# A change to a kernel

A Trainium2 kernel in raw Bass. Each change is traced through the code before it is run; then its result is given, and at the end why.

## The inputs

From the reference program:

~~~python
kernel_name = 'mk_sandwich_d2_jaxref_r4_0d4db4'
~~~

The reference program's inputs, by name, type and shape:

~~~text
L0_attn_x: float32 [2, 2048, 256]
L0_attn_rms1_w: float32 [256]
L0_attn_rms2_w: float32 [256]
L0_attn_W_in: float32 [1024, 256]
L0_attn_conv_w: float32 [512, 1, 4]
L0_attn_conv_b: float32 [512]
L0_attn_W_xproj: float32 [96, 512]
L0_attn_W_dt: float32 [512, 64]
L0_attn_b_dt: float32 [512]
L0_attn_A_log: float32 [512, 16]
L0_attn_D_skip: float32 [512]
L0_attn_W_out: float32 [256, 512]
L0_attn_W_router: float32 [8, 256]
L0_attn_gate_w: float32 [8, 512, 256]
L0_attn_up_w: float32 [8, 512, 256]
L0_attn_down_w: float32 [8, 256, 512]
L0_ffn_W_r: float32 [256, 256]
L0_ffn_W_k: float32 [256, 256]
L0_ffn_W_v: float32 [256, 256]
L0_ffn_mu_r: float32 [256]
L0_ffn_mu_k: float32 [256]
L1_attn_w_qkv: float32 [768, 256]
L1_attn_b_qkv: float32 [768]
L1_attn_w_o: float32 [256, 256]
L1_attn_b_o: float32 [256]
L1_ffn_ln1_weight: float32 [256]
L1_ffn_ln1_bias: float32 [256]
L1_ffn_ln2_weight: float32 [256]
L1_ffn_ln2_bias: float32 [256]
L1_ffn_qkv_weight: float32 [384, 256]
L1_ffn_proj_weight: float32 [256, 256]
L1_ffn_router_weight: float32 [8, 256]
L1_ffn_moe_w1: float32 [8, 256, 512]
L1_ffn_moe_w2: float32 [8, 512, 256]
~~~

## The kernel

This version passes the check below. Parts that the changes do not touch are left out, as marked.

~~~python
import concourse.bass as bass
from concourse import mybir
from contextlib import ExitStack
fp32 = mybir.dt.float32
bf16 = mybir.dt.bfloat16
i32 = mybir.dt.int32
u32 = mybir.dt.uint32
ALU = mybir.AluOpType
ACT = mybir.ActivationFunctionType
AX = mybir.AxisListType
P = 128
D = 256
# ... lines 13 to 16 left out
ED = 512
EC = ED // P
NS = 16
# ... lines 20 to 23 left out
NB = L // T
# ... lines 25 to 32 left out
def lin(unit, per, off):
    a, b, i = unit
    return per * b + off if i is None else i * (per * a) + (per * b + off)
class Link:
    def __init__(self, eng, sem, base=0, pad=None):
        self.eng, self.sem, self.n, self.base, self.pad = eng, sem, 0, base, pad
# ... lines 39 to 54 left out
    def sem(self, name):
        s = self.nc.alloc_semaphore(name=f"{self.tag}_{name}")
        self.sems.append(s)
        return s
# ... lines 59 to 91 left out
            pool.affine_select(out=per.ident[:], in_=per.ident[:], compare_op=ALU.not_equal, fill=1.0,
                               base=0, pattern=[[-1, P]], channel_multiplier=1).then_inc(s, 1)
            pool.memset(per.MU[:], 0.0).then_inc(s, 1)
            pool.memset(per.zero2[:], 0.0).then_inc(s, 1)
            pool.wait_ge(s, 4)
def mamba_phase(nc, io, per):
    H, LG, R2, ident = per.H, per.LG, per.R2, per.ident
    NBUF = 4
    with ExitStack() as ctx:
        m = Mem(nc, ctx, "a", per.sems)
        w_z = m.sb("w_z", [P, DC, ED])
        w_x = m.sb("w_x", [P, KC, DC, ED])
        w_proj = m.sb("w_proj", [P, EC, R + 2 * NS])
        w_dt = m.sb("w_dt", [R, ED])
        w_out = m.sb("w_out", [P, EC, D])
        w_router = m.sb("w_router", [P, DC, E])
        rms1 = m.sb("rms1", [P, DC])
        conv_b = m.sb("conv_b", [P, EC])
        b_dt = m.sb("b_dt", [P, EC])
        d_skip = m.sb("d_skip", [P, EC])
        a_log = m.sb("a_log", [P, EC, NS])
        a_neg = m.sb("a_neg", [P, EC, NS])
        diag_d = m.sb("diag_d", [P, EC, P])
        halfneg = m.sb("halfneg", [P, TJ, 2])
        xl = m.sb("xl", [P, TJ, D])
        mv = m.sb("mv", [P, TJ, 2])
        st = m.sb("st", [P, TJ, 6])
        pad = m.sb("pad", [P, 8])
        pv = m.sb("pv", [P, TJ, 2])
        neg = m.sb("neg", [P, TJ])
        pw = m.sb("pw", [P, TJ, 2])
        nb = m.sb("nb", [P, TJ, 2])
        st2 = m.sb("st2", [P, TJ, 6])
        mv2 = m.sb("mv2", [P, TJ, 2])
        ms = m.sb("ms", [P, TJ])
        eps_rms = m.sb("eps_rms", [P, TJ])
        shared = m.sb("shared", [P, DC * T])
        hn = shared[:].rearrange("p (a d) -> p a d", d=D)
        x1 = hn
        dbc = m.sb("dbc", [R + 2 * NS, T])
        hT = m.sb("hT", [P, DC, KC - 1 + T])
        halo = [m.sb(f"halo{s}", [P, DC, KC - 1]) for s in range(2)]
        xc = [m.sb(f"xc{s}", [P, EC, T]) for s in range(2)]
        z = [m.sb(f"z{s}", [P, EC, T]) for s in range(2)]
        delta = [m.sb(f"delta{s}", [P, EC, T]) for s in range(2)]
        u = [m.sb(f"u{s}", [P, EC, T]) for s in range(2)]
        b_bc = m.sb("b_bc", [P, NBUF, T])
        c_tok = [m.sb(f"c_tok{s}", [P, TJ, NS]) for s in range(2)]
        hs = [m.sb(f"hs{k}", [P, EC, T]) for k in range(NBUF)]
        carry = m.sb("carry", [P, 2, EC, NS])
        acc = [m.sb(f"acc{s}", [P, TJ, ED]) for s in range(2)]
# ... lines 143 to 149 stand in the diff
        hT_ps = [m.ps(f"h_ps{k}", [P, ED]) for k in range(2)]
        fx = m.ps("fx", [P, T])
        fy = m.ps("fy", [P, T])
        s_w = m.sem("weights")
        s_wm = m.sem("conv_weights")
        s_wx = m.sem("tap_weights")
        s_x = m.sem("x_loaded")
        s_rows = m.sem("rows_normed")
        s_rst = m.sem("rows_stored")
        s_const = m.sem("constants")
        s_prep = m.sem("prepared")
        s_mv = m.sem("moments")
        s_pv = m.sem("variance")
        s_rt = m.sem("rstd")
        s_pw = m.sem("shift")
        s_mv2 = m.sem("moments2")
        s_ms = m.sem("meansq")
        s_rr = m.sem("rms")
        s_hn = m.sem("hn")
        s_xn = m.sem("layer_norm")
        s_halo = m.sem("halo")
        s_full = {"X": m.sem("x_task_full"), "Y": m.sem("y_task_full")}
        s_free = {"X": m.sem("x_task_free"), "Y": m.sem("y_task_free")}
        s_zc = m.sem("z_silu")
        s_xc = m.sem("xc")
        s_bst = m.sem("b_rows_stored")
        s_bl = [m.sem(f"b_loaded{k}") for k in range(NBUF)]
        s_sp = m.sem("softplus_parts")
        s_q = m.sem("softplus_rounded")
        s_fix = m.sem("softplus_fix")
        s_sub = m.sem("softplus_fixed")
        s_ln = m.sem("ln")
        s_delta = m.sem("delta")
        s_u = m.sem("u")
        s_da = m.sem("dA")
        s_dbx = m.sem("dBx")
        s_scan = m.sem("scan")
# ... lines 187 to 193 stand in the diff
        s_x1 = m.sem("x1")
        s_yl = m.sem("last_y")
        s_yg = m.sem("last_y_gated")
        s_h1 = m.sem("x1_copied")
        s_d = m.sem("dve_chain")
        s_a = m.sem("act_chain")
        s_p = m.sem("pool_chain")
        EARLY = {1: ["y0"], 2: ["y3"], 3: ["f0", "f1"], 4: ["xc0.2"], 5: ["xc1.1"], 6: ["xc2.0"], 7: ["xc2.3"], 8: ["xc3.2"],
                 11: ["d2", "d3"], 12: ["z1"], 13: ["g0"]}
        LATE = {1: ["y1", "y2"], 2: ["o0"], 3: ["xc0.0", "xc0.1"], 4: ["xc0.3", "xc1.0"], 5: ["xc1.2", "xc1.3"],
                6: ["xc2.1", "xc2.2"], 7: ["xc3.0", "xc3.1"], 8: ["xc3.3", "o1"], 9: ["dt"], 10: ["d0", "d1"],
                11: ["ct", "z0"], 12: ["z2"], 13: ["g1", "z3"], 14: ["r"]}
        MID_ACT = {3: ["f0", "f1"], 6: ["xc1"], 7: ["xc2"], 10: ["dt"], 11: ["d2", "d3", "exp"], 12: ["z0", "z1"],
                   13: ["z2", "g0"], 14: ["z3"]}
        END_ACT = {4: ["xc0"], 8: ["silus"], 9: ["x1"], 10: ["d0", "d1"], 11: ["round", "ct"], 12: ["ln"], 13: ["g1"]}
        ON_X = ("y1", "y3", "f0", "xc0", "xc2", "o1", "d0", "d2", "ct", "z1", "z3", "g0")
        FRONT = ["f0", "f1", "xc0", "xc1", "xc2", "xc3", "dt", "d0", "d1", "d2", "d3", "ct", "z0", "z1", "z2", "z3"]
        def side(name):
            return "X" if name.split(".")[0] in ON_X else "Y"
        def first_parts(names, b):
            return [t.split(".")[0] for t in names if side(t) == b and ("." not in t or t.endswith(".0"))]
        SEQ = {b: [t for n in range(NS) for t in first_parts(EARLY.get(n, []) + LATE.get(n, []), b)] for b in "XY"}
# ... lines 216 to 223 stand in the diff
            if U is None:
                return FSEQ[b].index(name) + 1
            return lin(U, len(SEQ[b]), len(FSEQ[b]) + SEQ[b].index(name) + 1)
        def h2T_of(s):
            return acc[s][:, 0:DC, :]
        def loaded(U, n):
            return lin(U, 16 * (NS // NBUF), 16 * (n // NBUF + 1))
        def turned(U, n, j):
            return lin(U, NS * TJ, TJ * n + j + 1 + TURNED)
        def summed_count(U, n, j):
# ... lines 234 to 241 stand in the diff
        def slot(n, c):
            return SLOT[(n * EC + c) % (NS * EC)]
        def last_scan(n, c):
            g = n * EC + c - 1
            while SLOT[g % (NS * EC)] != slot(n, c):
                g -= 1
            return g
        def piled(U, n, j):
            return lin(U, NS * NPL, NPL * (n + 1) + PILED.index(j) + 1)
        ROWS = R + 2 * NS
        N_WEIGHTS = 16 * 11
        N_PREP = 1 + EC + 9
        PER_D = 2 * (2 + 2)
        SCANNED, TURNED, KEPT = EC, 8, 2 * NS
        def unit(i, hf):
            return (2, hf, i)
        def after(U):
            return (U[0], U[1] + 1, U[2])
        def before(U):
            return (U[0], U[1] - 1, U[2])
        block = ctx.enter_context(nc.Block())
        @block.sync
        def _(sp):
            xv = io["L0_attn_x"].rearrange("b (j p) d -> p (b j) d", p=P)
            sp.dma_start(xl[:], xv[:, 0:TJ, :]).then_inc(s_x, 16)
            sp.dma_start(w_m, io["w_in"][:, :, 0:ED]).then_inc(s_wm, 16)
            sp.dma_start(taps[:], io["conv_w"]).then_inc(s_wm, 16)
            for t, n in ((rms1, "rms1"), (conv_b, "conv_b"), (w_proj, "w_proj0"), (w_dt, "w_dt"), (b_dt, "b_dt"),
                         (a_log, "a_log"), (d_skip, "d_skip"), (w_out, "w_out"), (per.rms2, "rms2"), (w_router, "w_router0")):
                sp.dma_start(t[:], io[n]).then_inc(s_w, 16)
            sp.dma_start(w_z[:], io["w_in"][:, :, ED:]).then_inc(s_w, 16)
            rv = io["norm_rows"].rearrange("(t p) d -> p t d", p=P)
            sp.sem_inc(s_rst, 16)
            def store_b(s, q):
                rows = slice(q * NS // 2, (q + 1) * NS // 2)
                sp.dma_start(io["b_rows"][s, rows, :], dbc[R + q * NS // 2:R + (q + 1) * NS // 2, :]).then_inc(s_bst, 16)
            def load_b(n, s):
                sp.dma_start(b_bc[:, n % NBUF, :], io["b_rows"][s, n:n + 1, :].broadcast_to([P, T])).then_inc(s_bl[n % NBUF], 16)
            sp.wait_ge(s_free["Y"], FSEQ["Y"].index("dt") + 1)
            for q in range(2):
                store_b(0, q)
            sp.wait_ge(s_bst, 32)
            for n in range(NBUF):
                load_b(n, 0)
            with sp.Fori(0, NB) as i:
                for hf in range(2):
                    U = unit(i, hf)
                    F = after(U)
                    for n in range(NS):
                        if n == 1:
                            t0 = i * TJ + (BT if hf == 0 else TJ)
                            sp.wait_ge(s_xn, lin(U, 1, 1))
                            sp.dma_start(xl[:], xv[:, bass.ds(t0, TJ), :]).then_inc(s_x, 16)
                        if n == NS - NBUF:
                            sp.wait_ge(s_free["Y"], count("dt", U))
                            store_b(1 - hf, 0)
                        if n == NS - 1:
                            tile0 = i * TJ + (BT - TJ if hf == 0 else 0)
                            sp.wait_ge(s_rows, lin(U, 1, 1))
                            sp.dma_start(rv[:, bass.ds(tile0, TJ), :], hn).then_inc(s_rst, 16)
                        sp.wait_ge(s_dbx, lin(U, 2 * NS, 2 * n + 2))
                        if n == NS - NBUF:
                            store_b(1 - hf, 1)
                            sp.wait_ge(s_bst, lin(F, 32, 32))
                        load_b((n + NBUF) % NS, hf if n + NBUF < NS else 1 - hf)
            for k in range(NBUF):
                sp.wait_ge(s_bl[k], 16 * (2 * NB * (NS // NBUF) + 1))
            sp.wait_ge(s_rows, 2 * NB + 1)
            sp.dma_start(rv[:, TILES - TJ:, :], hn).then_inc(s_rst, 16)
            sp.wait_ge(s_rst, 16 * (2 * NB + 2))
        @block.gpsimd
        def _(pool):
            pool.memset(halfneg[:], -0.5).then_inc(s_const, 1)
            pool.memset(eps_rms[:], EPS_RMS).then_inc(s_const, 1)
            pool.memset(z[1][:], 0.0).then_inc(s_prep, 1)
            pool.memset(acc[1][:], 0.0).then_inc(s_prep, 1)
# ... lines 318 to 324 stand in the diff
                pool.tensor_tensor(pw[:], pv[:], halfneg[:], ALU.pow).then_inc(s_rt, 1)
                pool.wait_ge(s_rt, lin(F, 1, 1))
                pool.tensor_tensor(nb[:], pw[:], neg[:].unsqueeze(2).broadcast_to([P, TJ, 2]), ALU.mult).then_inc(s_pw, 1)
            def front_u(F, s, q):
                half = slice(2 * q, 2 * q + 2)
                pool.wait_ge(s_delta, lin(F, 2, q + 1))
                pool.tensor_tensor(u[s][:, half, :], delta[s][:, half, :], xc[s][:, half, :], ALU.mult).then_inc(s_u, 1)
            def rms(tile0, nth):
                pool.wait_ge(s_mv2, nth(1))
                pool.tensor_tensor(ms[:], mv2[:, :, 0], mv2[:, :, 0], ALU.mult).then_inc(s_ms, 1)
                pool.wait_ge(s_ms, nth(3) + -2)
                pool.tensor_tensor(ms[:], ms[:], eps_rms[:], ALU.add).then_inc(s_ms, 1)
                pool.wait_ge(s_ms, nth(3) + -1)
                pool.tensor_tensor(ms[:], ms[:], mv2[:, :, 1], ALU.add).then_inc(s_ms, 1)
                pool.wait_ge(s_ms, nth(3))
                pool.tensor_tensor(R2[:, bass.ds(tile0, TJ)], ms[:], halfneg[:, :, 0], ALU.pow).then_inc(s_rr, 1)
            def product(U, n, q, s):
# ... lines 342 to 356 stand in the diff
            for q in range(2):
                front_u(F0, 0, q)
                if q == 0:
                    pool.wait_ge(s_bl[0], 16)
                pool.wait_ge(s_u, q + 1)
                product(F0, 0, q, 0)
            with pool.Fori(0, NB) as i:
                for hf in range(2):
                    U = unit(i, hf)
                    F = after(U)
                    tile0 = i * TJ + (BT - TJ if hf == 0 else 0)
                    for n in range(NS):
                        if n == 2:
                            front_power(F)
                        if n == NS - 1:
                            pool.wait_ge(s_u, lin(F, 2, 2))
                        pool.wait_ge(s_turn, lin(U, NS * TJ, TJ * (n - 1) + TURNED))
                        pool.wait_ge(s_carry, lin(U, NS, n - 1 + KEPT))
# ... lines 375 to 381 stand in the diff
                            pool.wait_ge(s_xc, lin(F, 1, 1))
                            pool.wait_ge(s_free[side("xc3")], count("xc3", U))
# ... lines 384 to 390 stand in the diff
            link = Link(act, s_a)
            def moments(F):
                act.wait_ge(s_mv, lin(F, 1, 1))
                act.activation(neg[:], mv[:, :, 0], ACT.Copy, scale=-1.0)
                act.activation(pv[:, :, 0], mv[:, :, 1], ACT.Copy, bias=EPS_LN)
                act.activation(pv[:, :, 1], mv[:, :, 1], ACT.Copy, scale=1.0 + EPS_RMS, bias=EPS_LN * EPS_RMS).then_inc(s_pv, 1)
            def norms(F):
                act.wait_ge(s_pw, lin(F, 1, 1))
                for j in range(TJ):
                    last = act.activation(hn[:, j, :], xl[:, j, :], ACT.Identity, scale=pw[:, j, 1:2], bias=nb[:, j, 1:2])
                last.then_inc(s_hn, 1)
            def layer_norms(U, tile0):
                act.wait_ge(s_pw, lin(U, 1, 1))
                for j in range(TJ):
                    last = act.activation(H[:, bass.ds(tile0 + j, 1), :].rearrange("p a d -> p (a d)"), xl[:, j, :],
                                          ACT.Identity, scale=pw[:, j, 0:1], bias=nb[:, j, 0:1])
                last.then_inc(s_xn, 1)
            def evac(name, U, F, s, silu=False):
                b = side(name)
                ps = fx if b == "X" else fy
                done = s_free[b]
                act.wait_ge(s_full[b], count(name, U))
                k = int(name[-1]) if name[-1].isdigit() else 0
                if name in ("f0", "f1"):
                    act.activation(hT[:, k, KC - 1:], ps[:], ACT.Copy, scale=rms1[:, k:k + 1]).then_inc(done, 1)
                    if name == "f1":
                        act.wait_ge(s_free["X"], count("f0", U))
                        act.wait_ge(s_free["Y"], count("f1", U))
                        act.activation(hT[:, :, 0:KC - 1], halo[s][:], ACT.Copy).then_inc(s_halo, 1)
                        act.wait_ge(s_halo, lin(F, 2, 1))
                        act.activation(halo[s][:], hT[:, :, T:], ACT.Copy).then_inc(s_halo, 1)
                elif name[:2] == "xc":
                    if silu:
                        act.activation(xc[s][:, k, :], ps[:], ACT.Silu, bias=conv_b[:, k:k + 1]).then_inc(done, 1)
                    else:
                        act.activation(xc[s][:, k, :], ps[:], ACT.Copy).then_inc(done, 1)
                elif name[0] == "z":
                    act.activation(z[s][:, k, :], ps[:], ACT.Copy).then_inc(done, 1)
                elif name == "dt":
                    if U is not None:
                        act.wait_ge(s_bst, lin(U, 32, 32))
                    act.activation(dbc[:], ps[0:R + 2 * NS, :], ACT.Copy).then_inc(done, 1)
                elif name[0] == "d":
                    act.activation(u[s][:, k, :], ps[:], ACT.Abs, bias=b_dt[:, k:k + 1]).then_inc(s_sp, 1)
                    act.activation(delta[s][:, k, :], ps[:], ACT.Relu, bias=b_dt[:, k:k + 1]).then_inc(done, 1)
                elif name == "ct":
                    act.activation(c_tok[s][:], ps[:, 0:TJ * ROWS].rearrange("p (a n) -> p a n", n=ROWS)[:, :, R + NS:],
                                   ACT.Copy).then_inc(done, 1)
                elif name in ("g0", "g1"):
                    act.activation(h2T_of(s)[:, k, :], ps[:], ACT.Copy, scale=per.rms2[:, k:k + 1]).then_inc(done, 1)
            def copy_x1(tile0):
                for j in range(TJ):
                    last = act.activation(x1[:, j, :], H[:, bass.ds(tile0 + j, 1), :].rearrange("p a d -> p (a d)"), ACT.Copy)
                last.then_inc(s_h1, 1)
            def norm_rows(tile0):
                for j in range(TJ):
                    last = act.activation(hn[:, j, :], H[:, bass.ds(tile0 + j, 1), :].rearrange("p a d -> p (a d)"), ACT.Copy,
                                          scale=R2[:, bass.ds(tile0 + j, 1)])
                last.then_inc(s_rows, 1)
            def silus(U, F, s):
                for name in ("z2", "z3"):
                    act.wait_ge(s_free[side(name)], count(name, before(U)))
                act.activation(z[1 - s][:], z[1 - s][:], ACT.Silu).then_inc(s_zc, 1)
                for c in range(EC - 1):
                    act.wait_ge(s_free[side(f"xc{c}")], count(f"xc{c}", U))
                    last = act.activation(xc[s][:, c, :], xc[s][:, c, :], ACT.Silu, bias=conv_b[:, c:c + 1])
                last.then_inc(s_xc, 1)
                evac("xc3", U, F, s, silu=True)
            def softplus_exp(F, s):
                act.wait_ge(s_sp, lin(F, EC + 1, EC))
                act.activation(u[s][:], u[s][:], ACT.Exp, scale=-1.0).then_inc(s_sp, 1)
            def softplus_round(F, s):
                act.wait_ge(s_sp, lin(F, EC + 1, EC + 1))
                act.activation(acc[s][:].rearrange("p a b -> p (a b)"), u[s][:].rearrange("p a b -> p (a b)"), ACT.Copy,
                               bias=1.0).then_inc(s_q, 1)
            def softplus_ln(F, s):
                act.wait_ge(s_fix, lin(F, 2, 2))
                act.activation(u[s][:], u[s][:], ACT.Ln, bias=1.0).then_inc(s_ln, 1)
            def factor(U, n, c, s):
                k = n % NS
                act.wait_ge(s_scan, lin(U, NS * EC, last_scan(n, c) + 1 + SCANNED))
                act.activation(dA[slot(n, c)][:], delta[s][:, c, :], ACT.Exp, scale=a_neg[:, c, k:k + 1]).then_inc(s_da, 1)
            def copy_sums(U, s):
                for k, j in enumerate(PILED):
                    act.wait_ge(s_sum, piled(U, 0, j))
                    act.activation(acc[s][:, j, :], sum_ps[k][:], ACT.Copy).then_inc(s_sumc, 1)
            def weighted(U, n, j, s):
                if j not in OFF:
                    return
                act.wait_ge(s_turn, turned(U, n, j))
# ... lines 481 to 494 stand in the diff
            norms(F0)
            act.wait_ge(s_w, N_WEIGHTS)
            act.wait_ge(s_prep, N_PREP - 1 - EC)
            act.sem_inc(s_zc, 1)
            act.sem_inc(s_part, NO)
            for name in FRONT:
                if name == "xc0":
                    link(act.activation(a_neg[:], a_log[:], ACT.Exp))
                    act.activation(a_neg[:], a_neg[:], ACT.Copy, scale=-1.0).then_inc(s_prep, 1)
                    for c in range(EC):
                        act.activation(diag_d[:, c, :], ident[:], ACT.Copy, scale=d_skip[:, c:c + 1]).then_inc(s_prep, 1)
                if name == "ct":
                    softplus_exp(F0, 0)
                    softplus_round(F0, 0)
                if name == "z0":
                    softplus_ln(F0, 0)
                    for c in range(RING):
                        act.wait_ge(s_delta, c // 2 + 1)
                        act.activation(dA[slot(0, c)][:], delta[0][:, c, :], ACT.Exp, scale=a_neg[:, c, 0:1]).then_inc(s_da, 1)
                evac(name, None, F0, 0, silu=True)
                if name == "xc3":
                    for b in "XY":
                        act.wait_ge(s_free[b], max(FSEQ[b].index(t) for t in ("xc2", "xc3") if t in FSEQ[b]) + 1)
                    act.sem_inc(s_xc, 1)
            for b in "XY":
                act.wait_ge(s_free[b], len(FSEQ[b]))
            with act.Fori(0, NB) as i:
                for hf in range(2):
                    U = unit(i, hf)
                    F = after(U)
                    tile0 = i * TJ + (BT - TJ if hf == 0 else 0)
                    def task(name):
                        if name == "exp":
                            softplus_exp(F, 1 - hf)
                        elif name == "round":
                            softplus_round(F, 1 - hf)
                        elif name == "ln":
                            softplus_ln(F, 1 - hf)
                        elif name == "x1":
                            copy_x1(tile0)
                        elif name == "silus":
                            silus(U, F, 1 - hf)
                        else:
                            evac(name, U, F, 1 - hf)
                    for n in range(NS):
                        here = hf if n else 1 - hf
# ... lines 541 to 558 stand in the diff
                        if n == 2:
# ... lines 560 to 566 stand in the diff
                            norms(F)
                        if n == 14:
                            norm_rows(tile0)
                        for name in END_ACT.get(n, []):
                            task(name)
            end = (0, 2 * NB, None)
            for j in OFF:
                weighted(end, 0, j, 1)
            copy_sums(end, 1)
            act.wait_ge(s_free["Y"], len(FSEQ["Y"]) + 2 * NB * len(SEQ["Y"]) + 2)
            act.wait_ge(s_rst, 16 * (2 * NB + 1))
            copy_x1(TILES - TJ)
            for name in ("g0", "g1"):
                k = int(name[-1])
                act.wait_ge(s_full["Y"], len(FSEQ["Y"]) + 2 * NB * len(SEQ["Y"]) + 3 + k)
                act.activation(h2T_of(1)[:, k, :], fy[:], ACT.Copy, scale=per.rms2[:, k:k + 1]).then_inc(s_free["Y"], 1)
            act.wait_ge(s_rr, 2 * NB + 1)
            norm_rows(TILES - TJ)
        @block.vector
        def _(dve):
            dve.memset(hs[NBUF - 1][:], 0.0).then_inc(s_prep, 1)
            link = Link(dve, s_d, 0, pad)
            def stats(F):
                dve.wait_ge(s_x, lin(F, 16, 16))
                for j in range(TJ):
                    last = dve.bn_stats(st[:, j, :], xl[:, j, :])
                link(last, padded=True)
                for j in range(TJ):
                    last = dve.bn_aggr(mv[:, j, :], st[:, j, :])
                last.then_inc(s_mv, 1)
            def flat(t, q):
                return t[:].rearrange("p a b -> p (a b)")[:, q * 2 * T:(q + 1) * 2 * T]
            def softplus_fix(F, s):
                dve.wait_ge(s_q, lin(F, 1, 1))
                for q in range(2):
                    dve.scalar_tensor_tensor(out=flat(acc[s], q), in0=flat(acc[s], q), scalar=-1.0, in1=flat(u[s], q),
                                             op0=ALU.add, op1=ALU.subtract).then_inc(s_fix, 1)
            def softplus_sub(F, s):
                for q in range(2):
                    dve.wait_ge(s_fix, lin(F, 2, q + 1))
                    dve.tensor_tensor(flat(delta[s], q), flat(delta[s], q), flat(acc[s], q), ALU.subtract).then_inc(s_sub, 1)
            def softplus_add(F, s):
                dve.wait_ge(s_ln, lin(F, 1, 1))
                for q in range(2):
                    dve.wait_ge(s_sub, lin(F, 2, q + 1))
                    dve.tensor_tensor(flat(delta[s], q), flat(delta[s], q), flat(u[s], q), ALU.add).then_inc(s_delta, 1)
            def gated(U, c, s):
                b = side(f"y{c}")
                dve.wait_ge(s_full[b], count(f"y{c}", U))
                if c == 0:
                    dve.wait_ge(s_zc, lin(U, 1, 1))
# ... lines 618 to 634 left out
            def summed(U, n, j, s):
                if j not in ON:
# ... lines 637 to 640 left out
                if k == 0:
                    if j == 0:
                        dve.wait_ge(s_free[side("ct")], count("ct", before(U)))
                    dve.tensor_scalar(acc[s][:, j, :], hT_ps[j % 2][:], weight, None, ALU.mult).then_inc(s_acc, 1)
                    return
                dve.wait_ge(s_acc, lin(U, NS * ND, ND * (n - 1) + ON.index(j) + 1 + ND))
                dve.scalar_tensor_tensor(out=acc[s][:, j, :], in0=hT_ps[j % 2][:], scalar=weight,
                                         in1=acc[s][:, j, :], op0=ALU.mult, op1=ALU.add).then_inc(s_acc, 1)
# ... lines 649 to 658 left out
            dve.sem_inc(s_scan, SCANNED)
            dve.sem_inc(s_acc, ND)
# ... lines 661 to 719 left out
            end = (0, 2 * NB, None)
            for j in ON:
                summed(end, 0, j, 1)
# ... lines 723 to 737 left out
        def _(pe):
            pe.sem_inc(s_turn, TURNED)
            def output(ps, c, s):
                pe.matmul(ps[:], diag_d[:, c, :], xc[s][:, c, :], start=True, stop=False)
                for j in range(TJ):
                    last = pe.matmul(ps[:, j * P:(j + 1) * P], acc[s][:, j, c * P:(c + 1) * P], ident[:],
                                     start=False, stop=j == TJ - 1)
                return last
            def run(name, U, F, s, ps, part_=None):
                k = int(name[-1]) if name[-1].isdigit() else 0
                if name in ("f0", "f1"):
                    pe.wait_ge(s_hn, lin(F, 1, 1))
                    for j in range(TJ):
                        last = pe.transpose(ps[:, j * P:(j + 1) * P], hn[:, j, k * P:(k + 1) * P], ident[:])
                elif name[:2] == "xc":
                    for q in range(KC) if part_ is None else (part_,):
                        for d in range(DC):
                            last = pe.matmul(ps[:], w_x[:, q, d, k * P:(k + 1) * P], hT[:, d, q:q + T],
                                             start=q == 0 and d == 0, stop=q == KC - 1 and d == DC - 1)
                elif name[0] == "z":
                    for d in range(DC):
                        last = pe.matmul(ps[:], w_z[:, d, k * P:(k + 1) * P], hT[:, d, KC - 1:], start=d == 0, stop=d == DC - 1)
                elif name == "dt":
                    pe.wait_ge(s_xc, lin(F, 1, 1))
                    for c in range(EC):
                        last = pe.matmul(ps[0:R + 2 * NS, :], w_proj[:, c, :], xc[s][:, c, :], start=c == 0, stop=c == EC - 1)
                elif name == "ct":
                    for j in range(TJ):
                        last = pe.transpose(ps[:, j * ROWS:(j + 1) * ROWS], dbc[:, j * P:(j + 1) * P], ident[0:ROWS, 0:ROWS])
                elif name[0] == "d":
                    last = pe.matmul(ps[:], w_dt[:, k * P:(k + 1) * P], dbc[0:R, :], start=True, stop=True)
                elif name[0] == "y":
                    last = output(ps, k, s)
                elif name in ("o0", "o1"):
                    for j in range(2):
                        for c in range(EC):
                            last = pe.matmul(ps[:, j * D:(j + 1) * D], z[s][:, c, (2 * k + j) * P:(2 * k + j + 1) * P],
                                             w_out[:, c, :], start=c == 0, stop=c == EC - 1)
                elif name in ("g0", "g1"):
                    for j in range(TJ):
                        last = pe.transpose(ps[:, j * P:(j + 1) * P], x1[:, j, k * P:(k + 1) * P], ident[:])
                elif name == "r":
                    for j in range(TJ):
                        for d in range(DC):
                            last = pe.matmul(ps[:, j * E:(j + 1) * E], h2T_of(s)[:, d, j * P:(j + 1) * P],
                                             w_router[:, d, :], start=d == 0, stop=d == DC - 1)
                return last
            def task(name, U, F, s):
                whole, _, part_ = name.partition(".")
                b = side(name)
                if part_ in ("", "0"):
                    if not (U is None and count(whole, U) == 1):
                        pe.wait_ge(s_free[b], count(whole, U) + -1)
                    if whole == "xc0":
                        pe.wait_ge(s_halo, lin(F, 2, 2))
                    if whole in ("d0", "ct"):
# ... lines 794 to 800 stand in the diff
                    if whole == "g0":
                        pe.wait_ge(s_h1, lin(U, 1, 1))
                    if whole == "r":
                        pe.wait_ge(s_free["X"], count("g0", U))
                last = run(whole, U, F, s, fx if b == "X" else fy, int(part_) if part_ else None)
                if part_ in ("", str(KC - 1)):
                    last.then_inc(s_full[b], 1)
            def turn(U, n, j):
                q, m_ = (j - 2, n) if j >= 2 else (j + 2, n - 1)
                if q in ON:
                    pe.wait_ge(s_acc, lin(U, NS * ND, ND * m_ + ON.index(q) + 1 + ND))
                else:
                    pe.wait_ge(s_part, lin(U, NS * NO, NO * m_ + OFF.index(q) + 1 + NO))
                if j == 0:
                    pe.wait_ge(s_scan, lin(U, NS * EC, n * EC + SCANNED))
                for c in range(EC):
                    last = pe.transpose(hT_ps[j % 2][:, c * P:(c + 1) * P], hs[(n - 1) % NBUF][:, c, j * P:(j + 1) * P], ident[:])
                last.then_inc(s_turn, 1)
            def pile(U, n, j):
                pe.wait_ge(s_part, part_count(U, n, j))
                if n == 1:
                    pe.wait_ge(s_sumc, lin(U, NPL, PILED.index(j) + 1))
                pe.matmul(sum_ps[PILED.index(j)][:], ident[:], part[:, j // 2, :], start=n == 1, stop=n == 0).then_inc(s_sum, 1)
            F0 = (0, 0, None)
            pe.wait_ge(s_w, N_WEIGHTS)
            pe.wait_ge(s_wx, 1)
            for name in FRONT:
                task(name, None, F0, 0)
            pe.wait_ge(s_prep, N_PREP)
            for k in range(NPL):
                pe.matmul(sum_ps[k][:], ident[:], z[1][:, 0, :], start=True, stop=False)
            with pe.Fori(0, NB) as i:
                for hf in range(2):
                    U = unit(i, hf)
                    F = after(U)
                    for n in range(NS):
                        turn(U, n, 0)
                        turn(U, n, 1)
                        if n != 1:
                            pile(U, n - 1, 3)
                        for name in EARLY.get(n, []):
# ... lines 842 to 847 stand in the diff
                            task(name, U, F, 1 - hf)
            end = (0, 2 * NB, None)
            for j in range(TJ):
# ... lines 851 to 859 stand in the diff
                output(last_y[c], c, 1).then_inc(s_yl, 1)
            pe.wait_ge(s_yg, EC)
            y_end = len(FSEQ["Y"]) + 2 * NB * len(SEQ["Y"])
            for q, name in enumerate(("o0", "o1", "g0", "g1", "r")):
                pe.wait_ge(s_free["Y"], y_end + q)
                if name == "g0":
                    pe.wait_ge(s_h1, 2 * NB + 1)
                run(name, None, F0, 1, fy).then_inc(s_full["Y"], 1)
def routing_phase(nc, io, per, tag, load_weights):
    LG = per.LG
    G = TILES * E
    CH = 4
    PT = PAIRS // CH
    with ExitStack() as ctx:
        m = Mem(nc, ctx, tag, per.sems)
        mx = m.sb("mx", [P, TILES])
        prob = m.sb("prob", [P, TILES, E])
        rsum = m.sb("rsum", [P, TILES])
        v8 = m.sb("v8", [P, TILES, 8])
        i8 = m.sb("i8", [P, TILES, 8], u32)
        idx = m.sb("idx", [P, TILES, 2])
        lane = m.sb("lane", [P, E])
        one_hot = [m.sb(f"one_hot{k}", [P, TILES, E]) for k in range(2)]
        picks = m.sb("picks", [P, TILES, E], bf16)
        before = m.sb("before", [P, P], bf16)
        ones = m.sb("ones", [P, P], bf16)
        onesf = m.sb("onesf", [P, TILES])
        upto = m.sb("upto", [P, E, TILES])
        pos = m.sb("pos", [P, TILES, E])
        cnt = m.sb("cnt", [P, E])
        cnt_i = m.sb("cnt_i", [P, E], i32)
        tiles_f = m.sb("tiles_f", [P, E])
        cum = m.sb("cum", [P, E])
        base = m.sb("base", [P, E])
        hit = m.sb("hit", [P, TILES, E])
        slot_f = m.sb("slot_f", [P, PAIRS])
        slot_i = m.sb("slot_i", [P, 2, PAIRS], i32)
        col = m.sb("col", [P, PAIRS], bf16)
        row = m.sb("row", [P, PAIRS], bf16)
        lanes = m.sb("lanes", [P, P], bf16)
        number = m.sb("number", [P, PAIRS], bf16)
        part = m.sb("part", [P, 1])
        in_row = m.sb("in_row", [P, PAIRS, P], bf16)
        in_col = m.sb("in_col", [P, PAIRS, NP], bf16)
        marks = m.sb("marks", [P, PAIRS, 2, NP], bf16)
        who = m.sb("who", [P, NP])
        none = m.sb("none", [P, NP])
        whose = m.sb("whose", [P, NP])
        step_i = m.sb("step_i", [1, NP])
        plan_f = m.sb("plan_f", [1, NP])
        rank_ps = m.ps("rank", [P, G])
# ... lines 911 to 929 left out
        def _(pool):
# ... lines 931 to 937 left out
            pool.iota(part[:], pattern=[[0, 1]], base=0, channel_multiplier=1, allow_small_or_imprecise_dtypes=True).then_inc(s_c, 1)
# ... lines 939 to 943 left out
        def _(act):
# ... lines 945 to 947 left out
            for q in range(CH):
                t = slice(q * PT, (q + 1) * PT)
                act.wait_ge(s_col, q + 1)
                act.activation(marks[:, t, 0, :], in_col[:, t, :], ACT.Copy, scale=part[:, 0:1]).then_inc(s_lane, 1)
# ... lines 952 to 1242 left out
    def add(self, dve, link, U, s, t0, old=None):
        x = self.x
        dve.wait_ge(self.s_sc, lin(U, 1, 1))
        dve.tensor_tensor(x[:, bass.ds(t0, TJ), :], x[:, bass.ds(t0, TJ), :] if old is None else old, self.r[s][:],
                          ALU.add).then_inc(self.s_x, 1)
        dve.wait_ge(self.s_x, lin(U, 1, 1))
        link.carry_wait()
        if not self.again:
            return
        for j in range(TJ):
            last = dve.bn_stats(self.st2[:, j, :], x[:, t0 + j, :])
        link(last, padded=True)
        for j in range(TJ):
            last = dve.bn_aggr(self.agg2[:, j, :], self.st2[:, j, :])
        link(last, padded=True)
        dve.tensor_copy(self.per.MV[:, bass.ds(t0, TJ), :], self.agg2[:])
        last = dve.tensor_scalar(self.v2[s][:, 0, :], self.agg2[:, :, 1], EPS_LN, None, ALU.add)
        if self.twice:
            last = dve.tensor_scalar(self.v2[s][:, 1, :], self.agg2[:, :, 1], 1.0 + EPS_LN, EPS_LN * EPS_LN, ALU.mult, ALU.add)
        last.then_inc(self.s_v2, 1)
# ... lines 1263 to 1322 left out
            def add(u):
                if x_in is not None:
                    dve.wait_ge(s_xl[u % 2], 16 * (u // 2 + 1))
                res.add(dve, link, (0, u, None), u % 2, u * TJ, xl[u % 2][:] if x_in is not None else None)
# ... lines 1327 to 1367 left out
def channel_mix_phase(nc, io, per, x):
    with ExitStack() as ctx:
# ... lines 1370 to 1437 left out
        def _(dve):
            for s in range(2):
                dve.memset(halo[s][:], 0.0).then_inc(s_halo, 1)
            dve.sem_inc(s_mix, 2)
# ... lines 1442 to 1466 left out
            def body(U, s, n):
# ... lines 1468 to 1478 left out
                elif n == 1:
# ... lines 1480 to 1521 left out
def attention_matrix_phase(nc, io, per, x):
    with ExitStack() as ctx:
# ... lines 1524 to 1604 left out
        def _(pe):
            pe.wait_ge(s_c, 5)
            pe.sem_inc(s_g, 2)
# ... lines 1608 to 1656 left out
def attend_phase(nc, io, per, x):
# ... lines 1658 to 1663 left out
    with ExitStack() as ctx:
# ... lines 1665 to 1687 left out
        part = m.sb("part", [P, 2, Q, D])
# ... lines 1689 to 1867 left out
        def _(dve):
# ... lines 1869 to 1918 left out
            for n in range(N + LATE_R):
# ... lines 1920 to 1936 left out
                if has(o):
                    dve.wait_ge(s_d, c_pr)
                    for q in range(Q):
                        hk = slice(q * NHEAD, (q + 1) * NHEAD)
                        dve.tensor_tensor(heads(part[:, 0, q, :]), group(qkv[o % 2][:, q, D + 3 * KV:]), probs(pr[:, 0, hk]), ALU.mult)
                        last = dve.tensor_tensor(heads(part[:, 1, q, :]), group(qkv[o % 2][:, q, D + KV:D + 2 * KV]), probs(pr[:, 1, hk]),
                                                 ALU.mult)
                    c_part = mark(last)
                if has(o):
                    dve.wait_ge(s_d, c_part)
                    dve.tensor_tensor(att[o % 2][:, Q:, :], part[:, 0], part[:, 1], ALU.add).then_inc(s_att, 1)
# ... lines 1948 to 2171 left out
~~~

## The check

Each version is built for the chip and then run in the instruction-level simulator with its race detector on. The run must end, and the outputs must be finite and agree with the reference within bounds. A version can fail by a data race, a semaphore race, a deadlock, NaN or inf, wrong values, a read of memory that it has not written, or a refusal by the build. The simulator fills memory that was never written with NaN and refuses most reads of bytes that still belong to an earlier tile.

## Change 1, to the kernel above

~~~diff
--- before.py
+++ after.py
@@ -143,7 +143,7 @@
         part = m.sb("part", [P, TJ // 2, ED])
         w_m = hs[0][:, 0:DC, :]
         taps = hs[1]
-        RING = 3
+        RING = 2
         dA = [m.ps(f"dA{c}", [P, T]) for c in range(RING)]
         sum_ps = [m.ps(f"sum{k}", [P, ED]) for k in range(EC - RING)]
         last_y = dA + sum_ps
@@ -187,7 +187,6 @@
         s_turn = m.sem("h_transposed")
         s_acc = m.sem("summed_by_dve")
         s_part = m.sem("weighted_by_act")
-        s_add = m.sem("summed_by_pool")
         s_sum = m.sem("summed_by_pe")
         s_sumc = m.sem("sum_copied")
         s_carry = m.sem("carry")
@@ -216,8 +215,7 @@
         FSEQ = {b: [t for t in FRONT if side(t) == b] for b in "XY"}
         OFF = (1, 3)
         ON = tuple(j for j in range(TJ) if j not in OFF)
-        ND, NO, ADDS = len(ON), len(OFF), NS - 1
-        ADDED, PILED = OFF[0], OFF[1:]
+        ND, NO, PILED = len(ON), len(OFF), OFF
         NPL = len(PILED)
         def count(name, U):
             b = side(name)
@@ -234,8 +232,6 @@
             return lin(U, NS * ND, ND * n + ON.index(j) + 1 + ND)
         def part_count(U, n, j):
             return lin(U, NS * NO, NO * n + OFF.index(j) + 1 + NO)
-        def added_count(U, n, j):
-            return lin(U, ADDS, (n - 1 if n > 1 else 0) + 2)
         SLOT = [g % RING for g in range(NS * EC)]
         if RING == 3:
             SLOT[-1] = 1
@@ -318,7 +314,6 @@
             pool.memset(xc[1][:], 0.0).then_inc(s_prep, 1)
             pool.memset(part[:], 0.0).then_inc(s_prep, 1)
             pool.memset(H[:, BT - TJ:BT, :], 0.0).then_inc(s_prep, 1)
-            pool.sem_inc(s_add, 1)
             pool.wait_ge(s_const, 2)
             def front_power(F):
                 pool.wait_ge(s_pv, lin(F, 1, 1))
@@ -342,15 +337,6 @@
                 half = slice(2 * q, 2 * q + 2)
                 pool.tensor_tensor(hs[n % NBUF][:, half, :], u[s][:, half, :],
                                    b_bc[:, n % NBUF:n % NBUF + 1, :].broadcast_to([P, 2, T]), ALU.mult).then_inc(s_dbx, 1)
-            def add(U, n, j, s):
-                if j != ADDED or n == 1:
-                    return
-                pool.wait_ge(s_part, part_count(U, n, j))
-                if n == 0:
-                    pool.wait_ge(s_add, added_count(U, 0, j) + -1)
-                elif n > 2:
-                    pool.wait_ge(s_add, added_count(U, n - 1, j))
-                pool.tensor_tensor(acc[s][:, j, :], acc[s][:, j, :], part[:, j // 2, :], ALU.add).then_inc(s_add, 1)
             F0 = (0, 0, None)
             front_power(F0)
             pool.wait_ge(s_xc, 1)
@@ -375,7 +361,6 @@
                         pool.wait_ge(s_bl[(n + 1) % NBUF], loaded(U, n + 1))
                         for q in range(2):
                             product(U, n + 1, q, hf if n + 1 < NS else 1 - hf)
-                            add(U, n, 2 * q + 1, hf if n else 1 - hf)
                         if n == 12:
                             rms(tile0, lambda per_: lin(U, per_, per_))
                         if n == NS - 3:
@@ -384,7 +369,6 @@
                             for q in range(2):
                                 front_u(F, 1 - hf, q)
             end = (0, 2 * NB, None)
-            add(end, 0, ADDED, 1)
             rms(TILES - TJ, lambda per_: per_ * (2 * NB + 1))
         @block.scalar
         def _(act):
@@ -481,14 +465,8 @@
                 k = (n - 1) % NS
                 if n == 1 and j == OFF[0]:
                     act.wait_ge(s_free[side("ct")], count("ct", before(U)))
-                if j in PILED:
-                    act.wait_ge(s_sum, piled(U, n - 1, j))
-                    to = part[:, j // 2, :]
-                elif n == 1:
-                    to = acc[s][:, j, :]
-                else:
-                    act.wait_ge(s_add, added_count(U, 0, j) + -1 if n == 0 else added_count(U, n - 1, j))
-                    to = part[:, j // 2, :]
+                act.wait_ge(s_sum, piled(U, n - 1, j))
+                to = part[:, j // 2, :]
                 act.activation(to, hT_ps[j % 2][:], ACT.Copy, scale=c_tok[s][:, j, k:k + 1]).then_inc(s_part, 1)
             F0 = (0, 0, None)
             moments(F0)
@@ -541,18 +519,18 @@
                         there = hf if n + 1 < NS else 1 - hf
                         if n == NS - 1:
                             act.wait_ge(s_delta, lin(F, 2, 2))
-                        factor(U, n, 3, hf)
+                        factor(U, n, 2, hf)
                         weighted(U, n, 1, here)
                         if n == 1:
                             copy_sums(U, 1 - hf)
-                        factor(U, n + 1, 0, there)
+                        factor(U, n, 3, hf)
                         act.activation(carry[:, here, :, (n - 1) % NS], hs[(n - 1) % NBUF][:, :, T - 1],
                                        ACT.Copy).then_inc(s_carry, 1)
                         if n == 0:
                             layer_norms(U, i * TJ + BT * hf)
                         for name in MID_ACT.get(n, []):
                             task(name)
-                        factor(U, n + 1, 1, there)
+                        factor(U, n + 1, 0, there)
                         weighted(U, n, 3, here)
                         if n == 9:
                             act.wait_ge(s_free[side("o1")], count("o1", U))
@@ -560,7 +538,7 @@
                             act.wait_ge(s_rst, lin(U, 16, 16))
                         if n == 14:
                             act.wait_ge(s_rr, lin(U, 1, 1))
-                        factor(U, n + 1, 2, there)
+                        factor(U, n + 1, 1, there)
                         if n == 1:
                             moments(F)
                         if n == 2:
@@ -794,7 +772,6 @@
                         pe.wait_ge(s_free[side("dt")], count("dt", U))
                     if whole == "y0":
                         pe.wait_ge(s_acc, lin(U, NS * ND, 2 * ND))
-                        pe.wait_ge(s_add, lin(U, ADDS, 2))
                         pe.wait_ge(s_sumc, lin(U, NPL, NPL))
                     if whole == "o0":
                         pe.wait_ge(s_free["X"], count("y3", U))
@@ -842,6 +819,7 @@
                             task(name, U, F, 1 - hf)
                         turn(U, n, 2)
                         turn(U, n, 3)
+                        pile(U, n, 1)
                         if n == 0:
                             pile(U, 0, 3)
                         for name in LATE.get(n, []):
@@ -851,9 +829,9 @@
                 turn(end, 0, j)
                 if j == 1:
                     pile(end, -1, 3)
-            pile(end, 0, 3)
+            for j in PILED:
+                pile(end, 0, j)
             pe.wait_ge(s_acc, lin(end, NS * ND, 2 * ND))
-            pe.wait_ge(s_add, lin(end, ADDS, 2))
             pe.wait_ge(s_sumc, (2 * NB + 1) * NPL)
             pe.wait_ge(s_da, 2 * NB * NS * EC + RING)
             for c in range(EC):
~~~

### Trace

1. The diff, hunk by hunk:
   - `RING` goes from 3 to 2: two `dA` banks, two `sum_ps` banks, `last_y` still four.
   - `s_add` is removed.
   - `PILED = OFF = (1, 3)`, `NPL` = 2, and `ADDS`, `ADDED` are gone.
   - `added_count` is removed.
   - Pool loses its `sem_inc(s_add, 1)`, `add` and the calls of it, one of them at the end.
   - `weighted` always waits `s_sum` and writes `part[:, j // 2, :]`.
   - ACT's `factor` calls shift by one position.
   - PE's `y0` and the tail lose their `s_add` waits.
   - PE gains `pile(U, n, 1)` after `turn(U, n, 3)`, and the tail piles both j.

2. PSUM space. EC = 512/128 = 4. The banks are 2 `dA`, 2 `sum_ps`, 2 `hT_ps`, `fx` and `fy`: eight, if a [P, T] fp32 tile fills one bank, as [P, ED] does. The Trainium skill's PSUM page gives eight banks of 512 fp32, so the total is unchanged from 3+1+2+2 and fits.

3. Do the `factor` calls still match a ring of two? `SLOT` is g % 2, and the `RING == 3` patch is skipped. `last_scan(n, c)` yields g-2, so factor g waits for `s_scan` >= g-2+1+4, the seed being `SCANNED` = 4. The prologue fills `range(RING)`, g = 0 and 1. Trip n=0 then does (0,2), (0,3), (1,0), (1,1), which is g = 2, 3, 4, 5. Trip n=15 does g = 62, 63, 64, 65. Its last two use `there` = 1-hf, behind the `s_delta` wait at `n == NS - 1`. The total is 2·NB·64 + 2, equal to the tail's `2 * NB * NS * EC + RING`. The ring is in order. The DVE scan body is left out, but the g-order of `s_da` is the same as before.

4. Are operands legal and are the `part` bytes written? `part` is [P, TJ // 2, ED]. Index 0 serves j=1 and index 1 serves j=3, and Pool memsets the whole tile. The seed loop `for k in range(NPL)` now opens both `sum_ps` banks with start=True. Reading `part` as a moving operand for j=1 is the same form as for j=3. Nothing illegal appears here.

5. How does `s_sum` count? The formula is `lin(U, NS * NPL, NPL * (n + 1) + PILED.index(j) + 1)`, so for U=0:
   - (-1,1) is 1 and (-1,3) is 2.
   - (0,1) is 3 and (0,3) is 4.
   - (1,1) is 5.

   With the old `NPL` = 1, (-1,3) was 1, (0,3) was 2 and (1,3) was 3. PE then piled in exactly that order from zero, so the old formula was exact without a seed. The printed PE code has no `sem_inc(s_sum, ...)`, and the opening matmuls carry no increment. Some DVE lines are left out. A hidden seed there would have released ACT's `copy_sums(end, 1)` one pile early in the passing version, so the printed lines point to zero.

6. The new PE order, U=0. Trip n=0 has `pile(U, -1, 3)`, then after `turn` 3 `pile(U, 0, 1)`, then `pile(U, 0, 3)`. Trip n=1 skips the pile of (0,3) through `if n != 1` and reaches `pile(U, 1, 1)` only after the EARLY tasks and turns 2 and 3. Actual values are (-1,3) → 1, (0,1) → 2, (0,3) → 3, (1,1) → 4. No `pile(-1, 1)` exists in the first unit, so every real value is one below the formula. Each later unit adds 3+1+14·2 = 32, so the deficit stays one. Does the deficit only delay, or does it stop something?

7. Trip n=0 by hand. `s_part` is seeded with `NO` = 2.
   - `pile(-1, 3)` waits for 2·(-1)+1+1+2 = 2, is met, and leaves `s_sum` = 1.
   - `weighted(0, 1)` waits for `piled(U, -1, 1)` = 1, is met, and leaves `s_part` = 3.
   - PE's turn 3 needs `s_part` 3 for q=1, m=0 and is met.
   - `pile(0, 1)` needs 3, is met, and leaves `s_sum` = 2.
   - `weighted(0, 3)` waits for `piled(U, -1, 3)` = 2, is met, and leaves `s_part` = 4.
   - `pile(0, 3)` leaves `s_sum` = 3.

   The first trip survives, each wait being met by the following pile.

8. Trip n=1 on ACT. `weighted(1, 1)` waits for `piled(U, 0, 1)` = 3, is met, and leaves `s_part` = 5. Next is `copy_sums(U, 1 - hf)`. For j=1 it waits for 3, is met, and raises `s_sumc` to 1. For j=3 it waits for `piled(U, 0, 3)` = 4 while `s_sum` is 3. Only `pile(U, 1, 1)` can supply the fourth increment.

9. Can PE reach `pile(U, 1, 1)`? In trip n=1 PE does turns 0 and 1, then EARLY[1] = `["y0"]`. `y0` belongs to `task`, which executes `pe.wait_ge(s_sumc, lin(U, NPL, NPL))`, and that is 2 for U=0. `s_sumc` is 1, and its second increment is the j=3 copy in `copy_sums`. ACT therefore waits for PE's fourth pile, and PE waits for ACT's second copy. ACT's instruction stream takes its waits in order and so does PE's, so neither can go past. No other printed line increments `s_sum` or `s_sumc`.

10. Is an earlier failure possible? Before this point `part[:, 0]` is written with no outstanding reader. `part[:, 1]` is rewritten after `pile(-1, 3)`, whose increment precedes `s_sum` = 2. `acc[s]` at j=1 has lost Pool's adds and is written by `copy_sums` alone, which is consistent with the PSUM sum. Removed names: no printed line still uses `s_add`, `ADDS` or `ADDED`. The DVE body is partly left out and cannot be checked for them.

11. The tail, briefly. It piles (-1,3), (0,1), (0,3), ending at 64·NB+3, while `copy_sums(end, 1)` asks for `piled(end, 0, 3)` = 64·NB+4. That would also never be met, a second witness of the missing count.

12. Weighing. The ring change and the bank budget hold. The pile count lacks its first j=1 increment, and in the first unit's n=1 trip this closes a cycle between `copy_sums` and `y0`, independent of timing. No data race or wrong value is met before it. The forecast is a deadlock. The remaining doubt is a seed of `s_sum` or a leftover name in the unseen DVE lines.

Verdict before the run: it deadlocks (chance of passing: 4 in 100).

### Result

The version deadlocked.

~~~text
DeadlockException: Deadlock detected!
simulate(): machine quiescent with 30 timeline(s) still parked — deadlock:
  core 0 I-134: parked on SemWait { wait: SyncWait { sync_type: semaphore, id: 138, ant_name: Some("a_dBx"), wait_mode: sem_ge_reg, wait_value: None, wait_reg: Some("SP_tmp_131") }, receive_overhead_ns: 0 }
  core 0 I-13959: parked on SemWait { wait: SyncWait { sync_type: semaphore, id: 120, ant_name: Some("a_y_task_full"), wait_mode: sem_ge_reg, wait_value: None, wait_reg: Some("DVE_tmp_2252") }, receive_overhead_ns: 11 }
  core 0 I-354: parked on SemWait { wait: SyncWait { sync_type: semaphore, id: 110, ant_name: Some("a_variance"), wait_mode: sem_ge_reg, wait_value: None, wait_reg: Some("Pool_tmp_351") }, receive_overhead_ns: 35 }
  core 0 I-3610: parked on SemWait { wait: SyncWait { sync_type: semaphore, id: 144, ant_name: Some("a_sum_copied"), wait_mode: sem_ge_reg, wait_value: None, wait_reg: Some("PE_tmp_3607") }, receive_overhead_ns: 29 }
[cut]
~~~

## Trying a fix

Steps 5 to 9 found this: the PE wait on `a_sum_copied` is `y0`'s, blocked behind `copy_sums`; the ACT line is cut. `piled` counts a first j=1 pile that never runs. One starting increment of `s_sum` repairs every unit and the tail of step 11.

~~~diff
--- before.py
+++ after.py
@@ -716,4 +716,5 @@
         def _(pe):
             pe.sem_inc(s_turn, TURNED)
+            pe.sem_inc(s_sum, 1)
             def output(ps, c, s):
                 pe.matmul(ps[:], diag_d[:, c, :], xc[s][:, c, :], start=True, stop=False)
~~~

With the seed, piles (-1,3), (0,1), (0,3) and (1,1) bring `s_sum` to 2, 3, 4 and 5, exactly as `piled` asks, and the tail ends at 64·NB+4. The early release of `weighted(0, 1)` overwrites only zeroed `part[:, 0]`, which no pile reads before it. The remaining risk is the ring of two: the factor of g=2 relies on scan 0 for its `delta` order, and the scan body is left out. That risk looks small. Chance of passing: 87 in 100.

The patched version passed the check.

The passing run confirms that one starting increment of `s_sum` breaks the cycle and that the ring of two and the tail hold in the simulator; the patched version was not run on a chip. The patch cures the fault and gives up nothing of the change: the seed releases only the first overwrite of `part[:, 0]`, which no earlier pile reads. The forecast's words on scan 0 rest on left-out DVE lines.

## Why change 1 failed

The deciding rule is the code's count arithmetic: where the formula numbers an event that is neither executed nor seeded, every later value is one too low. A wait for an exact count is then met one increment late, and it deadlocks where that next increment stands behind the wait itself. In the passing kernel `PILED` was (3,), so the executed pile (-1,3) was count 1 and no number was skipped. The same waits would hang a chip too (not run).

The trace in hindsight. The forecast of a deadlock was right, and by the real cause; steps 6, 8 and 9 decide it and hold. Step 10 says too much with "alone": of the sums at j=1 only `copy_sums` writes `acc[s]`, but `softplus_round`, `softplus_fix` and `g1` write those bytes too. Step 5 inferred that `s_sum` has no seed without seeing the left-out DVE lines; the deadlock, and its removal by a single added increment, bear that out. The doubt of step 12 about leftover names is settled as well, since the version was built and simulated. The tail shortfall of step 11 was not reached in the failing run; in the patched version the total is 64·NB+4.

To carry over. When a change adds an entry to a list from which semaphore counts are computed, number the first trip's real increments against the formula. A first-trip event that the formula counts but the code does not execute needs to be executed after all or needs a seed, or the formula needs an offset that leaves it out.
